# A change to a kernel

A Trainium2 kernel in raw Bass. Each change is traced through the code before it is run; then its result is given, and at the end why.

## The inputs

The reference program's inputs, by name, type and shape:

~~~text
x: float32 [1250, 768]
src: int32 [20000]
dst: int32 [20000]
L0_gnn_W1: float32 [1024, 768]
L0_gnn_att_src1: float32 [8, 128]
L0_gnn_att_dst1: float32 [8, 128]
L0_gnn_b1: float32 [1024]
L0_gnn_W2: float32 [768, 1024]
L0_gnn_att_src2: float32 [1, 768]
L0_gnn_att_dst2: float32 [1, 768]
L0_gnn_b2: float32 [768]
L0_mix_ln1_g: float32 [768]
L0_mix_ln1_b: float32 [768]
L0_mix_qkv_w: float32 [768, 2304]
L0_mix_qkv_b: float32 [2304]
L0_mix_w_orf: float32 [12, 64, 384]
L0_mix_proj_w: float32 [768, 768]
L0_mix_proj_b: float32 [768]
L0_mix_ln2_g: float32 [768]
L0_mix_ln2_b: float32 [768]
L0_mix_fc1_w: float32 [768, 3072]
L0_mix_fc1_b: float32 [3072]
L0_mix_fc2_w: float32 [3072, 768]
L0_mix_fc2_b: float32 [768]
L0_ffn_P: float32 [8, 768, 16]
L0_ffn_C: float32 [8, 64, 16]
L0_ffn_W1: float32 [8, 64, 16, 32]
L0_ffn_b1: float32 [8, 64, 32]
L0_ffn_W2: float32 [8, 64, 32, 16]
L0_ffn_b2: float32 [8, 64, 16]
L0_ffn_G1: float32 [128, 256]
L0_ffn_g1b: float32 [256]
L0_ffn_G2: float32 [256, 768]
L0_ffn_g2b: float32 [768]
L1_gnn_W1: float32 [768, 768]
L1_gnn_a_src1: float32 [8, 96]
L1_gnn_a_dst1: float32 [8, 96]
L1_gnn_b1: float32 [768]
L1_gnn_W2: float32 [768, 768]
L1_gnn_a_src2: float32 [1, 768]
L1_gnn_a_dst2: float32 [1, 768]
L1_gnn_b2: float32 [768]
L1_mix_W_qkv: float32 [768, 2304]
L1_mix_W_proj: float32 [768, 768]
L1_mix_b_proj: float32 [768]
L1_mix_gamma: float32 [768]
L1_mix_beta: float32 [768]
L1_mix_random_features: float32 [256, 64]
L1_ffn_w_in: float32 [512, 768]
L1_ffn_g_in: float32 [768]
L1_ffn_w_out: float32 [768, 256]
L1_ffn_g_out: float32 [256]
~~~

## The kernel

This version passes the check below. Parts that the changes do not touch are left out, as marked.

~~~python
from contextlib import ExitStack, contextmanager
import numpy as np
import concourse.bass as bass
from concourse import mybir
F32 = mybir.dt.float32
BF16 = mybir.dt.bfloat16
F32R = mybir.dt.float32r
F16 = mybir.dt.float16
I32 = mybir.dt.int32
I16 = mybir.dt.int16
ACT = mybir.ActivationFunctionType
ALU = mybir.AluOpType
AX = mybir.AxisListType
N = 1250
E = 20000
D = 768
NT = 10
TP = N // NT
KB = D // 128
# ... lines 20 to 28 left out
ES, ER, EM, EH = 8, 16, 64, 32
# ... lines 30 to 68 left out
def split_tile(dve, full, parts, t, split):
    cols = slice(t * TP, (t + 1) * TP)
# ... lines 71 to 73 left out
def edge_stage(nc, ident, src, dst, lower, key_off, key_val, adj_d):
    with Stage(nc, "edge") as S:
# ... lines 76 to 95 left out
        with nc.Block() as block:
# ... lines 97 to 124 left out
            def _(dve):
# ... lines 126 to 130 left out
                steps_done.done(dve.scalar_tensor_tensor(out=key[:], in0=endf[:, 0, :], scalar=float(N),
                                                         in1=endf[:, 1, :], op0=ALU.mult, op1=ALU.add))
# ... lines 133 to 135 left out
                def set_diag(i):
                    if i >= 2:
                        dve.wait_ge(bc_done, i - 1)
                    dve.tensor_tensor(diag[:, i % 2], ident[0:TP, 0:TP].unsqueeze(1).to_broadcast([TP, EB, TP]),
                                      key[:, i * EB:(i + 1) * EB].unsqueeze(2).to_broadcast([TP, EB, TP]),
                                      ALU.mult).then_inc(diag_done, 1)
                set_diag(0)
                for i in range(steps):
                    cols = slice(i * EB, (i + 1) * EB)
# ... lines 145 to 153 left out
                    dve.tensor_tensor(below[:], eq[:], lowb[:].unsqueeze(1).to_broadcast([TP, EB, TP]),
                                      ALU.mult).then_inc(cmp_done, 1)
# ... lines 156 to 164 left out
                steps_done.done(dve.tensor_tensor(key_val[:], cnt[:], first[:], ALU.mult))
                steps_done.wait()
                steps_done.done(dve.tensor_tensor(offf[:], offf[:], first[:], ALU.mult))
# ... lines 168 to 177 left out
def norm_stage(nc, name, ident, eps, x_d, add_d, bias_d, sum_d, normed_d, gain_cols, shift_cols, yT):
    parts = isinstance(yT, tuple)
    second = gain_cols is not None
    with Stage(nc, name) as S:
        x = S.sb("x", [TP, NT, D])
        add = S.sb("add", [TP, NT, D]) if add_d is not None else None
# ... lines 184 to 198 left out
        with nc.Block() as block:
            @block.sync
            def _(sp):
                n_stored = 0
                for h in range(2):
                    rows = slice(h * half, (h + 1) * half)
                    sp.dma_start(x[:, rows, :], tokens(x_d)[:, rows, :]).then_inc(x_ld[h], 16)
# ... lines 206 to 219 left out
                if n_stored:
                    sp.wait_ge(stored, 16 * n_stored)
            @block.vector
            def _(dve):
                steps_done = Chain(dve, chain)
                steps_done.done(dve.memset(epst[:], eps))
                if add_d is not None:
                    dve.wait_ge(add_ld, 32)
                for t in range(NT):
                    if t % half == 0:
                        dve.wait_ge(x_ld[t // half], 16)
                    if add_d is not None:
                        steps_done.done(dve.tensor_tensor(add[:, t, :], add[:, t, :], bias[:], ALU.add))
                        steps_done.wait()
                        steps_done.done(dve.tensor_tensor(add[:, t, :], add[:, t, :], x[:, t, :], ALU.add))
                        steps_done.wait()
                        dve.tensor_copy(x[:, t, :], add[:, t, :]).then_inc(sum_ready, 1)
                        dve.wait_ge(sum_ready, t + 1)
                    for k in range(2):
                        steps_done.done(dve.bn_stats(stats[:, t, k, :], x[:, t, k * 384:(k + 1) * 384]))
                    steps_done.wait()
                    dve.bn_aggr(mv[:, 0, t, :], stats[:, t, :, :]).then_inc(var_ready, 1)
                def normalise(r, signal):
                    dve.wait_ge(std_ready, r + 1)
                    steps_done.done(dve.reciprocal(rstd[:, r, :], std[:, r, :]))
                    steps_done.wait()
                    dve.wait_ge(var_ready, (r + 1) * NT)
                    for t in range(NT):
                        ins = dve.tensor_scalar(x[:, t, :], x[:, t, :], mv[:, r, t, 0:1], rstd[:, r, t:t + 1],
                                                ALU.subtract, ALU.mult)
                        ins.then_inc(signal, 1)
                if second:
                    normalise(0, normed)
                    for t in range(NT):
                        dve.wait_ge(normed, t + 1)
                        for k in range(2):
                            steps_done.done(dve.bn_stats(stats[:, t, k, :], x[:, t, k * 384:(k + 1) * 384]))
                        steps_done.wait()
                        dve.bn_aggr(mv[:, 1, t, :], stats[:, t, :, :]).then_inc(var_ready, 1)
                    if normed_d is not None:
                        dve.wait_ge(stored, 16)
                    normalise(1, final)
                else:
                    normalise(0, normed)
                if parts:
                    for t in range(NT):
                        dve.wait_ge(kept, t + 1)
                        split_tile(dve, full[:, t % 2], yT, t, split)
            @block.scalar
            def _(act):
                for r in range(2 if second else 1):
                    act.wait_ge(chain, 1)
                    act.wait_ge(var_ready, (r + 1) * NT)
                    act.activation(std[:, r, :], mv[:, r, :, 1], ACT.Sqrt, bias=epst[:, 0:1]).then_inc(std_ready, 1)
                if second:
                    act.wait_ge(cols_ld, 32)
                for t in range(NT):
                    act.wait_ge(turned, t + 1)
                    if parts and t >= 2:
                        act.wait_ge(split, 2 * t - 2)
                    tile = full[:, t % 2] if parts else yT[:, :, t * TP:(t + 1) * TP]
                    if second:
                        for kb in range(KB):
                            ins = act.activation(tile[:, kb, :], tps[:, t % 2, kb * 128:kb * 128 + TP], ACT.Identity,
                                                 scale=cols[:, 0, kb:kb + 1], bias=cols[:, 1, kb:kb + 1])
                    else:
                        ins = act.copy(tile, tps[:, t % 2, 0:KB * 128].rearrange("p (kb n) -> p kb n", kb=KB)[:, :, 0:TP])
                    ins.then_inc(kept, 1)
            @block.tensor
            def _(pe):
                for t in range(NT):
                    pe.wait_ge(final if second else normed, t + 1)
                    if t >= 2:
                        pe.wait_ge(kept, t - 1)
                    for kb in range(KB):
                        ins = pe.transpose(tps[:, t % 2, kb * 128:kb * 128 + TP], x[:, t, kb * 128:(kb + 1) * 128],
                                           ident[0:TP, 0:TP])
                    ins.then_inc(turned, 1)
def performer_stage(nc, name, y_parts, w_d, bias_cols, vbias_d, feat_d, per_head, m, scale, eps, out_d, edges=None, scan=None):
    mb_n = m // 128
# ... lines 300 to 305 stand in the diff
    with Stage(nc, name) as S:
        w = S.sb("w", [128, 2, KB, 128])
        qk_parts = [S.sb(f"qk_{s}", [128, 2, KB, 128], F32R) for s in ("hi", "lo")]
        v_parts = [S.sb(f"v_{s}", [128, 2, KB, 128], F32R) for s in ("hi", "lo")]
        feat = S.sb("feat", [128, 2, 2, m])
        qs = S.sb("qs", [128, 2, N])
        ks = S.sb("ks", [128, 2, N])
        v = S.sb("v", [TP, NT, 4, vw])
        kphi = S.sb("kphi", [TP, 2, NT, m])
        qphi = S.sb("qphi", [128, 2, mb_n, N])
        ktv = S.sb("ktv", [128, 2, mb_n, vw])
        den = S.sb("den", [TP, NT])
        rden = S.sb("rden", [TP, NT])
        o = S.sb("o", [TP, NT, 128])
        lnm = S.sb("lnm", [128, 1])
        wide = S.ps("wide", [128, 5, 512])
        proj = wide[:, 0:3, :].rearrange("p b n -> p (b n)")
        ktv_ps = S.ps("ktv_ps", [128, 512])
        o_ps = S.ps("o_ps", [128, 2, 512])
        feat_ld = [S.sem("feat_ld0"), S.sem("feat_ld1")]
        w_ld, w_high, w_split, o_st = S.sem("w_ld"), S.sem("w_high"), S.sem("w_split"), S.sem("o_st")
        bias_ld, const_set = S.sem("bias_ld"), S.sem("const_set")
        proj_done, plain_done, square_done, v_proj, v_done = (S.sem(s) for s in (
            "proj_done", "plain_done", "square_done", "v_proj", "v_done"))
        phi_done, exp_done, ktv_done, ktv_kept, o_done, o_kept, chain = (S.sem(s) for s in (
            "phi_done", "exp_done", "ktv_done", "ktv_kept", "o_done", "o_kept", "chain"))
        added = S.sem("added")
        o_tiles = [(0, 0, 7), (1, 7, 3)]
        biased = bias_cols is not None
        bcols = S.sb("bcols", [128, 12]) if biased else None
        vbias = S.sb("vbias", [TP, D]) if biased else None
        passes = ((0, 1), (1, 0), (0, 0))
        scan = MaxScan(S, *scan, slots=1) if scan is not None else None
        with nc.Block() as block:
            if scan is not None:
                @block.gpsimd
                def _(pool):
                    scan.load(pool)
            if edges is not None:
                @block.gpsimd
                def _(pool):
                    add_edges(nc, pool, edges[0], edges[1], added, edges[2])
            @block.sync
            def _(sp):
                sp.nop().then_inc(o_st, 16)
                if biased:
                    sp.dma_start(bcols[:], bias_cols).then_inc(bias_ld, 16)
                    sp.dma_start(vbias[:], row_bcast(vbias_d, TP)).then_inc(bias_ld, 16)
                def load_w(c0, c1):
                    for k, c in enumerate((c0, c1)):
                        sp.dma_start(w[:, k], kblocks(w_d)[:, :, bass.ds(c, 128)]).then_inc(w_ld, 16)
                def load_qk(g):
                    load_w(g * 128, g * 128 + D)
                def load_v(i):
                    load_w(i * 256 + 2 * D, i * 256 + 2 * D + 128)
                def load_features(g, u):
                    for x in range(2):
                        f = feat_d[bass.ds(g * 2 + x, 1), :, :].rearrange("a c m -> (a c) m") if per_head else feat_d
                        sp.dma_start(feat[64 * x:64 * x + 64, u, x, :], f).then_inc(feat_ld[u], 16)
                def store(g):
                    sp.wait_ge(o_kept, g * 4 + 5)
                    sp.dma_start(tokens(out_d)[:, :, bass.ds(g * 128, 128)], o[:]).then_inc(o_st, 16)
                load_v(0)
                sp.wait_ge(w_split, 1)
                load_qk(0)
                load_features(0, 0)
                load_features(1, 1)
                sp.wait_ge(w_split, 2)
                load_qk(1)
                with sp.Fori(0, HP // 2 - 1) as i:
                    sp.wait_ge(w_split, i * 3 + 3)
                    load_v(i + 1)
                    sp.wait_ge(o_done, i * 4 + 1)
                    load_features(i * 2 + 2, 0)
                    store(i * 2)
                    sp.wait_ge(w_split, i * 3 + 4)
                    load_qk(i * 2 + 2)
                    sp.wait_ge(w_split, i * 3 + 5)
                    load_qk(i * 2 + 3)
                    sp.wait_ge(o_done, i * 4 + 3)
                    load_features(i * 2 + 3, 1)
                    store(i * 2 + 1)
                store(HP - 2)
                store(HP - 1)
                sp.wait_ge(o_st, 16 * HP + 16)
            @block.tensor
            def _(pe):
                pe.wait_ge(const_set, 6)
                with pe.Fori(0, HP // 2) as i:
                    for u in range(2):
                        g = i * 2 + u
                        pe.wait_ge(exp_done, g * (2 * n_phi) + 1)
                        if u == 0:
                            pe.wait_ge(w_split, i * 3 + 1)
                            for t in range(NT):
                                for kb in range(KB):
                                    for n, (yp, wp) in enumerate(passes):
                                        ins = pe.matmul(wide[0:TP, t // 2, t % 2 * 256:t % 2 * 256 + 256],
                                                        y_parts[yp][:, kb, t * TP:(t + 1) * TP], v_parts[wp][:, :, kb, :],
                                                        start=(kb == 0 and n == 0), stop=(kb == KB - 1 and n == 2))
                                if t % 2 == 1:
                                    ins.then_inc(v_proj, 1)
                        pe.wait_ge(w_split, i * 3 + 2 + u)
                        for k in range(2):
                            for c, (c0, cn) in enumerate(CHUNKS):
                                if k == 1:
                                    pe.wait_ge(plain_done, g * 12 + 2 * c + 2)
                                elif u == 0:
                                    pe.wait_ge(v_done, i * 5 + c + 1)
                                for kb in range(KB):
                                    for n, (wp, yp) in enumerate(passes):
                                        ins = pe.matmul(proj[:, c0:c0 + cn], qk_parts[wp][:, k, kb, :],
                                                        y_parts[yp][:, kb, c0:c0 + cn],
# ... lines 419 to 444 stand in the diff
                                for t in range(NT):
                                    ins = pe.matmul(ktv_ps[:, mb * vw:(mb + 1) * vw],
                                                    kphi[:, x, t, mb * 128:(mb + 1) * 128], v[:, t, 2 * u + x, :],
# ... lines 448 to 454 stand in the diff
                                for t in range(t0, t0 + tn):
                                    for mb in range(mb_n):
                                        ins = pe.matmul(o_ps[0:TP, bank, (t - t0) * vw:(t - t0 + 1) * vw],
                                                        qphi[:, x, mb, t * TP:(t + 1) * TP], ktv[:, x, mb, :],
# ... lines 459 to 468 stand in the diff
                        outputs(0).then_inc(o_done, 1)
                        k_t_v(1)
                        outputs(1).then_inc(o_done, 1)
            @block.scalar
            def _(act):
                act.wait_ge(const_set, 6)
                act.nop().then_inc(exp_done, 1)
# ... lines 476 to 502 stand in the diff
            def _(dve):
                for s in (ktv_kept, o_kept):
                    dve.nop().then_inc(s, 1)
                for u in range(2):
                    dve.memset(feat[64:128, u, 0, :], -0.5 * scale).then_inc(const_set, 1)
                    dve.memset(feat[0:64, u, 1, :], -0.5 * scale).then_inc(const_set, 1)
                dve.memset(lnm[:], -0.5 * float(np.log(m))).then_inc(const_set, 1)
                dve.memset(v[:, :, :, HD:vw], 1.0).then_inc(const_set, 1)
                def split_w(parts, n):
                    dve.wait_ge(w_ld, n * 32 + 32)
                    dve.tensor_copy(parts[0][:], w[:]).then_inc(w_high, 1)
                    dve.wait_ge(w_high, n + 1)
                    dve.tensor_tensor(parts[1][:], w[:], parts[0][:].bitcast(F32), ALU.subtract).then_inc(w_split, 1)
                def pairs(i, last):
                    for b in range(NT // 2):
                        dve.wait_ge(v_proj, i * 5 + b + 1)
                        got = wide[0:TP, b, :].rearrange("p (t x c) -> p t x c", t=2, x=4)
                        to = v[:, 2 * b:2 * b + 2, :, 0:HD]
                        if biased:
                            vb = vbias[:, bass.ds(i * 256, 256)].rearrange("p (x c) -> p x c", x=4)
                            ins = dve.tensor_tensor(to, got, vb.unsqueeze(1).to_broadcast([TP, 2, 4, HD]), ALU.add)
                        else:
                            ins = dve.tensor_copy(to, got)
                        ins.then_inc(v_done, 1)
                    for u in range(2):
                        g = i * 2 + u
                        steps_done = Chain(dve, chain, g * 6)
                        for k, dest in enumerate((qs, ks)):
                            for c, (c0, cn) in enumerate(CHUNKS):
                                dve.wait_ge(proj_done, g * 6 + k * 3 + c + 1)
                                for x in range(2):
                                    rows = slice(64 * x, 64 * x + 64)
                                    if biased:
                                        ins = dve.tensor_scalar(dest[rows, x, c0:c0 + cn], proj[rows, c0:c0 + cn],
                                                                bcols[rows, bass.ds(g + k * KB, 1)], None, ALU.add)
# ... lines 538 to 543 stand in the diff
                            split_w(v_parts, i * 3 + 3)
                        if scan is not None:
                            scan.head(dve, g + 1, 0, g + 1)
                        def keep_ktv(x):
                            dve.wait_ge(ktv_done, g * 2 + x + 1)
                            dve.tensor_copy(ktv[:, x], ktv_ps[:, 0:mb_n * vw].rearrange("p (a b) -> p a b", a=mb_n)
                                            ).then_inc(ktv_kept, 1)
                        def keep_out(x):
                            dve.wait_ge(o_done, g * 2 + x + 1)
                            if x == 0:
                                dve.wait_ge(o_st, g * 16 + 16)
                            got = [o_ps[0:TP, b, 0:tn * vw].rearrange("p (t w) -> p t w", t=tn) for b, _, tn in o_tiles]
                            for (_, t0, tn), a in zip(o_tiles, got):
                                steps_done.done(dve.tensor_scalar(den[:, t0:t0 + tn], a[:, :, HD], eps, None, ALU.add))
                            steps_done.wait()
                            steps_done.done(dve.reciprocal(rden[:], den[:]))
                            steps_done.wait()
                            for (_, t0, tn), a in zip(o_tiles, got):
                                dve.tensor_tensor(o[:, t0:t0 + tn, x * HD:(x + 1) * HD], a[:, :, 0:HD],
                                                  rden[:, t0:t0 + tn].unsqueeze(2).to_broadcast([TP, tn, HD]),
                                                  ALU.mult).then_inc(o_kept, 1)
                        keep_ktv(0)
                        if u == 1 and not last:
                            split_w(qk_parts, i * 3 + 4)
                        keep_out(0)
                        keep_ktv(1)
                        keep_out(1)
                split_w(v_parts, 0)
                split_w(qk_parts, 1)
                if biased:
                    dve.wait_ge(bias_ld, 32)
                if scan is not None:
                    dve.wait_ge(scan.mask_ld, 16)
                    scan.head(dve, 0, 0, 0)
                with dve.Fori(0, HP // 2 - 1) as i:
                    pairs(i, False)
                pairs(HP // 2 - 1, True)
                if scan is not None:
                    scan.head(dve, HP + 1, 0, HP + 1)
def proj_stage(nc, name, ident, attn_d, w_d, bias_d, xn_d, x_d, sum_d, eps, gain, shift, yT, ahead=()):
    turn = yT is not None
    with Stage(nc, name) as S:
        a = S.sb("a", [TP, NT, D])
        h = S.sb("h", [TP, NT, D])
        x = S.sb("x", [TP, NT, D])
        w = S.sb("w", [128, KB, D])
        aT = S.sb("aT", [128, 2, KB, TP])
        bias = S.sb("bias", [TP, D])
        rows = S.sb("rows", [128, 2, KB if turn else D])
        stats = S.sb("stats", [TP, NT, 2, 6])
        mv = S.sb("mv", [TP, NT, 2])
        std = S.sb("std", [TP, NT])
        rstd = S.sb("rstd", [TP, NT])
        epst = S.sb("epst", [TP, 1])
        full = S.sb("full", [128, 2, KB, TP]) if turn else None
        tps = S.ps("tps", [128, 2, 1024])
        hps = S.ps("hps", [128, 2, 1024])
        split, full_ready = S.sem("split"), S.sem("full_ready")
        a_ld, xn_ld, x_ld = ([S.sem(f"{s}{half}") for half in range(2)] for s in ("a_ld", "xn_ld", "x_ld"))
        w_ld, bias_ld = S.sem("w_ld"), S.sem("bias_ld")
        rows_ld, chain = S.sem("rows_ld"), S.sem("chain")
        turned, kept, h_done, h_read, var_ready, std_ready = (S.sem(s) for s in (
            "turned", "kept", "h_done", "h_read", "var_ready", "std_ready"))
        normed, sum_ready, stored = S.sem("normed"), S.sem("sum_ready"), S.sem("stored")
        ahead_ld = S.sem("ahead_ld")
        with nc.Block() as block:
            @block.sync
            def _(sp):
                sp.dma_start(w[:], kblocks(w_d)).then_inc(w_ld, 16)
                sp.dma_start(bias[:], row_bcast(bias_d, TP)).then_inc(bias_ld, 16)
                for to, src_d, sem, half in ((a, attn_d, a_ld, 0), (h, xn_d, xn_ld, 0), (a, attn_d, a_ld, 1),
                                             (x, x_d, x_ld, 0), (h, xn_d, xn_ld, 1), (x, x_d, x_ld, 1)):
                    tiles = slice(half * NT // 2, (half + 1) * NT // 2)
                    sp.dma_start(to[:, tiles, :], tokens(src_d)[:, tiles, :]).then_inc(sem[half], 16)
                for k, r in enumerate((gain, shift)):
                    if turn:
                        sp.dma_start(rows[:, k, :], r).then_inc(rows_ld, 16)
                    else:
                        sp.dma_start(rows[0:TP, k, :], row_bcast(r, TP)).then_inc(rows_ld, 16)
                for to, src_d in ahead:
# ... lines 624 to 659 left out
            def _(act):
# ... lines 661 to 674 left out
                if turn:
                    act.wait_ge(rows_ld, 32)
                    for t in range(NT):
# ... lines 678 to 680 left out
                        for kb in range(KB):
                            ins = act.activation(full[:, t % 2, kb, :],
                                                 tps[:, t % 2, kb * 128:kb * 128 + TP], ACT.Identity,
                                                 scale=rows[:, 0, kb:kb + 1], bias=rows[:, 1, kb:kb + 1])
                        ins.then_inc(kept, 1)
            @block.vector
            def _(dve):
# ... lines 688 to 692 left out
                def project(t):
# ... lines 694 to 699 left out
                    got = hps[0:TP, t % 2, :].rearrange("p (c n) -> p c n", c=2)[:, :, 0:384]
                    dve.tensor_tensor(both, both, got, ALU.add).then_inc(h_read, 1)
# ... lines 702 to 706 left out
                def normalise(t):
# ... lines 708 to 715 left out
                    dve.tensor_scalar(dst, h[:, t, :], mv[:, t, 0:1], rstd[:, t:t + 1],
                                      ALU.subtract, ALU.mult).then_inc(normed, 1)
                    if not turn:
                        dve.wait_ge(normed, t + 1)
                        steps_done.done(dve.tensor_tensor(h[:, t, :], h[:, t, :], rows[0:TP, 0, :], ALU.mult))
                        steps_done.done(dve.tensor_tensor(x[:, t, :], x[:, t, :], rows[0:TP, 1, :], ALU.add))
# ... lines 722 to 732 left out
def dense_stage(nc, name, xT, w_d, ob_n, bias_cols, func, outT):
    with Stage(nc, name) as S:
# ... lines 735 to 738 left out
        with nc.Block() as block:
# ... lines 740 to 744 left out
            def _(pe):
                pe.wait_ge(in_ld, 32)
                for g in range(ob_n):
                    if g >= 2:
                        pe.wait_ge(kept, g - 1)
                    for c0, cn in CHUNKS:
                        ins = pe.matmul(ps[:, g % 2, c0:c0 + cn], w[:, g, :], xT[:, c0:c0 + cn], start=True, stop=True)
# ... lines 752 to 758 left out
def fc1_stage(nc, yT, w_d, bias_cols, hidden, mask_d, rows_d, mx):
# ... lines 760 to 763 left out
    with Stage(nc, "fc1") as S:
# ... lines 765 to 771 left out
        with nc.Block() as block:
# ... lines 773 to 787 left out
            def _(pe):
                with pe.Fori(0, ob_n // 2) as i:
                    for u in range(2):
                        pe.wait_ge(w_split, i * 2 + u + 1)
                        pe.wait_ge(kept, i * 2 + u + 1)
                        for c0, cn in CHUNKS:
                            for kb in range(KB):
                                for n, (wp, yp) in enumerate(((w_hi, 1), (w_lo, 0), (w_hi, 0))):
                                    ins = pe.matmul(ps[:, u, c0:c0 + cn], wp[:, u, kb, :], yT[yp][:, kb, c0:c0 + cn],
# ... lines 797 to 850 left out
def dense_add_stage(nc, name, ident, xT, kb_n, w_d, bias_cols, sum_d, out_d, ahead=()):
    ob_n = KB
    with Stage(nc, name) as S:
# ... lines 854 to 863 left out
        with nc.Block() as block:
            @block.sync
            def _(sp):
                sp.dma_start(bias[:], bias_cols).then_inc(bias_ld, 16)
                for g in range(ob_n + 2):
                    u = g % 2
                    cols = slice(g * 128, (g + 1) * 128)
# ... lines 871 to 874 left out
                    if g >= 2:
                        old = slice((g - 2) * 128, (g - 1) * 128)
# ... lines 877 to 890 left out
            def _(pe):
# ... lines 892 to 898 left out
                for g in range(ob_n):
                    pe.wait_ge(w_ld[g % 2], 16 * (g // 2 + 1))
                    for c, (c0, cn) in enumerate(CHUNKS):
                        if g:
                            pe.wait_ge(kept, 3 * (g - 1) + c + 1)
                        for kb in range(kb_n):
                            ins = pe.matmul(ps[:, c0:c0 + cn], w[:, g % 2, kb, :], xT[:, kb, c0:c0 + cn],
# ... lines 906 to 911 left out
            def _(act):
                act.wait_ge(bias_ld, 16)
                for g in range(ob_n):
                    for c, (c0, cn) in enumerate(CHUNKS):
# ... lines 916 to 918 left out
                        act.activation(y[:, g % 2, c0:c0 + cn], ps[:, c0:c0 + cn], ACT.Identity,
# ... lines 920 to 927 left out
def mask_stage(nc, ident, adj_d, mask_d, counts_d):
    with Stage(nc, "mask") as S:
# ... lines 930 to 935 left out
        with nc.Block() as block:
# ... lines 937 to 960 left out
            def _(dve):
                for d in range(NT):
                    dve.wait_ge(turned, d + 1)
                    dve.tensor_scalar(mask[:, d, :].rearrange("p (s n) -> p s n", s=NT),
                                      tps[0:TP, d % 2, 0:NT * 128].rearrange("p (s n) -> p s n", s=NT)[:, :, 0:TP],
                                      0.0, NEG, ALU.is_equal, ALU.mult).then_inc(kept, 1)
def gat_project_stage(nc, name, ident, x_d, k, act_kind, bias_d, w_d, heads, width, asrc_d, adst_d, h, a_s, a_d, rows_d,
# ... lines 968 to 973 left out
    with Stage(nc, name) as S:
# ... lines 975 to 982 left out
        rows = S.sb("rows", [heads * NT, TP])
# ... lines 984 to 997 left out
        with nc.Block() as block:
            @block.sync
            def _(sp):
# ... lines 1001 to 1019 left out
                sp.dma_start(rows_d[0:heads * N].rearrange("(a n) -> a n", n=TP), rows[:]).then_inc(stored, 16)
# ... lines 1021 to 1029 left out
            def _(pe):
# ... lines 1031 to 1042 left out
                for t in range(NT):
# ... lines 1044 to 1048 left out
                    for c in range(2):
                        cols = slice(c * half, (c + 1) * half)
                        for kb in range(kb_n):
                            if t == 0 and c == 0:
                                pe.wait_ge(w_split, kb + 1)
                            for n, (xp, wp) in enumerate(((xT_hi, w_lo), (xT_lo, w_hi), (xT_hi, w_hi))):
# ... lines 1055 to 1062 left out
            def _(act):
                def keep_h(t):
                    act.wait_ge(h_done, t + 1)
                    for c in range(2):
                        got = hps[0:TP, t % 2, c * 512:c * 512 + half].rearrange("p (h c) -> p h c", h=hh)
                        to = h[:, t, c * hh:(c + 1) * hh, 0:width] if heads > 1 else h[:, t, :, c * half:(c + 1) * half]
                        ins = act.copy(to, got)
# ... lines 1070 to 1092 left out
                act.copy(rows[:], tps[0:heads * NT, 0, 0:TP]).then_inc(rows_kept, 1)
            @block.vector
            def _(dve):
                steps_done = Chain(dve, chain)
                def terms(t):
                    dve.wait_ge(h_kept, t + 1)
                    for r, to in enumerate((a_s, a_d)):
                        steps_done.done(dve.tensor_tensor(
                            prod[:, r, :].rearrange("p (h c) -> p h c", h=heads), h[:, t, :, 0:width],
                            att[:, r, :].rearrange("p (h c) -> p h c", h=heads), ALU.mult))
                    steps_done.wait()
                    for r, to in enumerate((a_s, a_d)):
# ... lines 1105 to 1142 left out
    def __init__(self, S, mask, rows_d, heads, mx, room=None, slots=2):
# ... lines 1144 to 1180 left out
def gat_shift_stage(nc, name, ident, heads, a_s, a_d, mx, a_s02, shift_d, scan=None):
    with Stage(nc, name) as S:
        m = S.sb("m", [TP, heads, NT])
        shift = S.sb("shift", [TP, 2, heads, NT])
        rows = S.sb("rows", [heads * NT, 2, TP])
# ... lines 1186 to 1189 left out
        with nc.Block() as block:
            @block.sync
            def _(sp):
# ... lines 1193 to 1195 left out
                sp.dma_start(shift_d[:, 0:heads * N].rearrange("r (a n) -> a r n", n=TP), rows[:]).then_inc(stored, 16)
                sp.wait_ge(stored, 16)
            @block.vector
            def _(dve):
# ... lines 1200 to 1205 left out
                steps_done.done(dve.tensor_scalar(a_s02[:], a_s[:], 0.2, None, ALU.mult))
                steps_done.wait()
                steps_done.done(dve.scalar_tensor_tensor(out=m[:], in0=mx[:], scalar=0.2, in1=mx[:],
                                                         op0=ALU.mult, op1=ALU.max))
                steps_done.wait()
                dve.tensor_tensor(shift[:, 0], a_d[:], m[:], ALU.subtract).then_inc(shift_ready, 1)
                dve.scalar_tensor_tensor(out=shift[:, 1], in0=a_d[:], scalar=0.2, in1=m[:],
                                         op0=ALU.mult, op1=ALU.subtract).then_inc(shift_ready, 1)
                for r in range(2):
                    dve.wait_ge(turned, r + 1)
                    dve.tensor_copy(rows[:, r, :], tps[0:heads * NT, r, 0:TP]).then_inc(kept, 1)
# ... lines 1217 to 1222 left out
def gat_attend_stage(nc, name, adj, heads, width, h, a_s, a_s02, shift_d, out_d, h_d=None):
# ... lines 1224 to 1227 left out
    with Stage(nc, name) as S:
# ... lines 1229 to 1251 left out
        with nc.Block() as block:
            @block.sync
            def _(sp):
# ... lines 1255 to 1266 left out
                def store(k, u, c0):
                    sp.dma_start(tokens(out_d)[:, :, bass.ds(c0, per)], o[:, u]).then_inc(o_st[u], 16)
                if heads == 1:
                    for k, c0 in enumerate(starts):
                        sp.wait_ge(o_kept, 4 * (k + 3))
                        store(k, k % 2, c0)
# ... lines 1273 to 1296 left out
            def _(dve):
                dve.nop().then_inc(p_done, 2)
                dve.nop().then_inc(o_kept, 8)
                def normalise(hd, k, u):
# ... lines 1301 to 1308 left out
                    got = [ops[0:TP, u, b, 0:tn * w].rearrange("p (t w) -> p t w", t=tn) for b, (_, tn) in enumerate(banks)]
                    if k == 0:
                        for (t0, tn), a in zip(banks, got):
# ... lines 1312 to 1315 left out
                    for (t0, tn), a in zip(banks, got):
                        dve.tensor_tensor(o[:, u, t0:t0 + tn, :], a[:, :, 0:per],
                                          rden[:, t0:t0 + tn].unsqueeze(2).to_broadcast([TP, tn, per]),
                                          ALU.mult).then_inc(o_kept, 1)
                def weights(hd, before=None):
                    for s in range(NT):
# ... lines 1322 to 1327 left out
                        dve.scalar_tensor_tensor(out=p[:, s, :], in0=e1[:, s % 2, :], scalar=1.0, in1=adj[:, s, :],
                                                 op0=ALU.min, op1=ALU.mult).then_inc(p_done, 1)
# ... lines 1330 to 1340 left out
            def _(pe):
                def block_sums(hd, k, c0, u):
# ... lines 1343 to 1346 left out
                    elif k >= 2:
                        pe.wait_ge(o_kept, (k + 1) * 4)
                    for s in range(NT):
# ... lines 1350 to 1352 left out
                        rhs = h[:, s, bass.ds(hd, 1), c0:c0 + w]
                        for b, (t0, tn) in enumerate(banks):
# ... lines 1355 to 1362 left out
                def body(hd, u):
                    for k, c0 in enumerate(starts):
                        block_sums(hd, k, c0, u if heads > 1 else k % 2)
                pe.nop().then_inc(p_used, NT)
                loop(pe, body)
def router_stage(nc, ident, xT, p_d, c_d, w1_d, b1_d, z_parts_d, w1_parts_d, b1_parts_d, w_parts_d, wT):
    sm = ES * EM
    with Stage(nc, "router") as S:
# ... lines 1371 to 1391 left out
        diff, exp_done, chosen, turned, w_kept = (S.sem(s) for s in ("diff", "exp_done", "chosen", "turned", "w_kept"))
        chain, z_split, w_split, w1_split, b1_split, stored, pchain = (S.sem(s) for s in (
            "chain", "z_split", "w_split", "w1_split", "b1_split", "stored", "pchain"))
        with nc.Block() as block:
# ... lines 1396 to 1427 left out
            def _(pe):
                pe.wait_ge(p_ld, 16)
                for c0, cn in CHUNKS:
                    for kb in range(KB):
                        ins = pe.matmul(zps[:, c0:c0 + cn], pw[:, kb, :], xT[:, kb, c0:c0 + cn],
# ... lines 1433 to 1452 left out
            def _(act):
                act.wait_ge(z_done, 1)
                act.copy(zT[:], zps[:, 0:N]).then_inc(z_kept, 1)
                def keep_scores(t):
                    act.wait_ge(s_done, t + 1)
                    if t >= 2:
                        act.wait_ge(exp_done, t - 1)
                    act.copy(raw[:, t % 2, 0].rearrange("p s m -> p (s m)"), sps[0:TP, t % 2, :]).then_inc(s_kept, 1)
                keep_scores(0)
                for t in range(NT):
# ... lines 1463 to 1467 left out
                    act.activation(e[:, t % 2], raw[:, t % 2], ACT.Exp).then_inc(exp_done, 1)
# ... lines 1469 to 1472 left out
            def _(dve):
# ... lines 1474 to 1476 left out
                for t in range(NT):
# ... lines 1478 to 1491 left out
                    dve.wait_ge(exp_done, t + 1)
# ... lines 1493 to 1500 left out
                    dve.tensor_tensor(wgt[:, u, :].rearrange("p (s m) -> p s m", s=ES), e[:, u, 0],
                                      rtot[:].unsqueeze(2).to_broadcast([TP, ES, EM]), ALU.mult).then_inc(chosen, 1)
# ... lines 1503 to 1514 left out
                dve.tensor_scalar(w16[:, 1], rest[:], 4096.0, None, ALU.mult).then_inc(w_split, 1)
def expert_stage(nc, z_parts_d, w1_parts_d, b1_parts_d, w_parts_d, spread_d, w2_d, b2_d, wT, comb_d):
# ... lines 1517 to 1520 left out
    with Stage(nc, "expert") as S:
# ... lines 1522 to 1541 left out
        with nc.Block() as block:
            @block.sync
            def _(sp):
# ... lines 1545 to 1548 left out
                def load(s, u):
                    rows = bass.ds(s * ER, ER)
                    for k, (a, b) in enumerate(NPART):
                        sp.dma_start(z[k * ER:(k + 1) * ER, u, :], z_parts_d[a, rows, :]).then_inc(in_ld[u], 16)
                        sp.dma_start(w1[k * ER:(k + 1) * ER, u, :], w1_parts_d[b, rows, :]).then_inc(in_ld[u], 16)
# ... lines 1554 to 1577 left out
            def _(pe):
# ... lines 1579 to 1581 left out
                with pe.Fori(0, ES // 2) as i:
                    base = i * (2 * steps)
                    def hidden(q):
                        u, c, ch, j, c0, cn = at(q)
# ... lines 1586 to 1588 left out
                        pe.matmul(hps[:, q % 3, 0:cn], w1[0:ZK, u, j * 128:(j + 1) * 128], z[0:ZK, u, c0:c0 + cn],
                                  start=True, stop=True).then_inc(h_done, 1)
                        pe.wait_ge(wgel_done, base + q + 1)
                        pe.matmul(wps[:, q % 3, 0:cn], spread[:, j, :], wp[:, u, c0:c0 + cn],
# ... lines 1593 to 1595 left out
                    for q0 in range(0, 2 * steps, EG):
                        u, c, ch, j0, c0, cn = at(q0)
# ... lines 1598 to 1601 left out
                        if j0 == 0:
                            pe.matmul(cps[0:32, ch % 2, 0:cn], b2[:, u, :], wT[:, bass.ds(i, 1), c0:c0 + cn],
                                      start=True, stop=False, tile_position=(0, 0), skip_group_check=True)
                        pe.wait_ge(wgel_done, base + q0 + EG + 3)
                        for e in range(EG):
                            j = j0 + e
                            pe.matmul(cps[32 * e:32 * e + 32, ch % 2, 0:cn],
                                      w2[:, u, j:j + 2, :].rearrange("p j r -> p (j r)"), wgel[:, (q0 + e) % W, 0:cn],
# ... lines 1610 to 1612 left out
            def _(act):
                act.nop().then_inc(gel_done, 3)
                with act.Fori(0, ES // 2) as i:
                    base = i * (2 * steps)
                    for q in range(2 * steps):
                        u, c, ch, j, c0, cn = at(q)
                        act.wait_ge(h_done, base + q + 1)
                        act.wait_ge(wgel_done, base + q + 1)
                        act.activation(gel[:, q % 3, 0:cn], hps[:, q % 3, 0:cn], ACT.Gelu_apprx_tanh).then_inc(gel_done, 1)
            @block.vector
            def _(dve):
# ... lines 1624 to 1630 left out
                with dve.Fori(0, ES // 2) as i:
                    base = i * (2 * steps)
                    def keep_sums(ch):
                        u, c = ch // 3, ch % 3
                        c0, cn = chunk[c]
# ... lines 1636 to 1638 left out
                        dve.tensor_copy(comb[:, u, c0:c0 + cn], cps[:, ch % 2, 0:cn]).then_inc(comb_kept, 1)
                    for q in range(2 * steps):
                        u, c, ch, j, c0, cn = at(q)
# ... lines 1642 to 1647 left out
                        dve.tensor_tensor(wgel[:, q % W, 0:cn], gel[:, q % 3, 0:cn], wps[:, q % 3, 0:cn],
                                          ALU.mult).then_inc(wgel_done, 1)
# ... lines 1650 to 1676 left out
def bitlinear_stage(nc, ident, x_d, add_d, bias_d, win_d, wout_d, gin_d, gout_d, out_d):
# ... lines 1678 to 1680 left out
    with Stage(nc, "bit") as S:
# ... lines 1682 to 1719 left out
        with nc.Block() as block:
# ... lines 1721 to 1734 left out
            def _(pe):
# ... lines 1736 to 1739 left out
                for r, wq in enumerate((winq, woutq)):
                    kb_n, cols = layers[r][1], layers[r][2]
                    cs = cols // 2
                    for t in range(NT):
# ... lines 1744 to 1754 left out
                        elif n >= 2:
# ... lines 1756 to 1762 left out
            def _(act):
# ... lines 1764 to 1766 left out
                for r in range(2):
                    width = (D, H)[r]
                    for t in range(NT):
                        act.wait_ge(normed if r == 0 else y_ready, t + 1)
                        act.activation(junk[:, r, 0:width], xn[:, t, :] if r == 0 else y[:, t, :], ACT.Square,
# ... lines 1772 to 1790 left out
            def _(dve):
# ... lines 1792 to 1797 left out
                for k, wt in enumerate((win, wout)):
                    dve.tensor_reduce(wabs[:, k:k + 1], wt[:], AX.XY, ALU.add, apply_absolute_value=True).then_inc(wsum_done, 1)
                dve.wait_ge(wmean_done, 1)
                for k, (_, kb_n, cols) in enumerate(layers):
                    steps_done.done(dve.tensor_scalar(wmean[:, k:k + 1], mps[:, k:k + 1], 1.0 / (kb_n * 128 * cols), 1e-5,
                                                      ALU.mult, ALU.max))
# ... lines 1804 to 1806 left out
                for k, (wt, wq) in enumerate(((win, winq), (wout, woutq))):
                    steps_done.done(dve.tensor_scalar(wt[:], wt[:], wscale[:, k:k + 1], ROUND, ALU.mult, ALU.add))
# ... lines 1809 to 1827 left out
                for t in range(NT):
                    dve.tensor_scalar(xn[:, t, :], x[:, t, :], mv[:, t, 0:1], rstd[:, 0, t:t + 1],
                                      ALU.subtract, ALU.mult).then_inc(normed, 1)
                dve.wait_ge(normed, NT)
                dve.wait_ge(g_ld, 32)
                for r in range(2):
                    rows, gain = ((xn, gin), (y, gout))[r]
# ... lines 1835 to 1838 left out
                    for t in range(NT):
                        steps_done.done(dve.scalar_tensor_tensor(out=rows[:, t, :], in0=rows[:, t, :],
                                                                 scalar=rstd[:, 1 + r, t:t + 1], in1=gain[:],
                                                                 op0=ALU.mult, op1=ALU.mult))
                    steps_done.wait()
                    steps_done.done(dve.tensor_reduce(amax[:, r, :], rows[:], AX.X, ALU.max, apply_absolute_value=True))
# ... lines 1845 to 1848 left out
                    steps_done.done(dve.tensor_scalar(back[:, r, :], amax[:, r, :], wmean[0:TP, r:r + 1], 1.0 / 127.0,
                                                      ALU.mult, ALU.mult))
                    steps_done.wait()
                    steps_done.done(dve.tensor_scalar(ascale[:, r, :], ascale[:, r, :], 127.0, None, ALU.mult))
                    steps_done.wait()
                    def read_product(t):
                        n = r * NT + t
                        if r == 0:
                            dve.wait_ge(sig_done, t + 1)
                            ins = dve.scalar_tensor_tensor(out=y[:, t, :], in0=ups[0:TP, n % 2, 0:H],
                                                           scalar=back[:, 0, t:t + 1], in1=sig[:, t % 2, :],
                                                           op0=ALU.mult, op1=ALU.mult)
                            ins.then_inc(y_ready, 1)
                        else:
                            dve.wait_ge(up_done, n + 1)
                            got = ups[0:TP, n % 2, :].rearrange("p (c n) -> p c n", c=2)[:, :, 0:D // 2]
                            both = x[:, t, :].rearrange("p (c n) -> p c n", c=2)
                            dve.scalar_tensor_tensor(out=both, in0=got, scalar=back[:, 1, t:t + 1], in1=both,
                                                     op0=ALU.mult, op1=ALU.add).then_inc(out_ready, 1)
                    for t in range(NT):
                        n = r * NT + t
                        steps_done.done(dve.tensor_scalar(rows[:, t, :], rows[:, t, :], ascale[:, r, t:t + 1], ROUND,
                                                          ALU.mult, ALU.add))
                        steps_done.wait()
                        steps_done.done(dve.tensor_scalar(rows[:, t, :], rows[:, t, :], ROUND, 127.0, ALU.subtract, ALU.min))
# ... lines 1874 to 1876 left out
                        dve.tensor_scalar(q[:, n % 2, 0:width], rows[:, t, :], -128.0, None, ALU.max).then_inc(q_ready, 1)
# ... lines 1878 to 2016 left out
~~~

## The check

Each version is built for the chip and then run in the instruction-level simulator with its race detector on. The run must end, and the outputs must be finite and agree with the reference within bounds. A version can fail by a data race, a semaphore race, a deadlock, NaN or inf, wrong values, a read of memory that it has not written, or a refusal by the build. The simulator fills memory that was never written with NaN and refuses most reads of bytes that still belong to an earlier tile. The race detector takes semaphore waits and drains, with what follows from them, as order. Queue order serves between TensorE's matmuls and transposes, except in the row-tile case below; on another engine it does not order a compute instruction's write after an earlier compute instruction's read, whatever the distance. It also counts as data races, when nothing orders them, two engines on one PSUM bank and 32-partition quadrant, reads included; two matmuls from different row tiles of one tiling mode into one bank and quadrant; and two Pool instructions in which different Q7 cores both read or both write the same 16 partitions, the cores being counted from each operand's start partition. A wait on an engine's compute instruction covers its earlier compute instructions. Most reads of SBUF or PSUM bytes last written under another tensor's name are refused, padding included.

## Change 1, to the kernel above

~~~diff
--- before.py
+++ after.py
@@ -300,6 +300,7 @@
     per = 512 // m
     n_k = NT // per
     n_phi = n_k + 3 * mb_n
+    Q0, K0 = (0, n_k + n_phi), (3 * mb_n, n_phi)
     phi_banks = [3, 4, 0, 1, 2]
     ring = len(phi_banks)
     vw = HD + 1
@@ -419,26 +420,28 @@
                                                         start=(kb == 0 and n == 0), stop=(kb == KB - 1 and n == 2))
                                 ins.then_inc(proj_done, 1)
                         def features(j, products):
-                            if j >= ring:
+                            if 2 <= j < ring:
+                                pe.wait_ge(plain_done, g * 12 + 6 + 2 * (j - 1))
+                            elif j >= ring:
                                 pe.wait_ge(exp_done, g * (2 * n_phi) + j - ring + 2)
                             for out, lhsT, rhs in products:
                                 ins = pe.matmul(out, lhsT, rhs, start=True, stop=True)
                             ins.then_inc(phi_done, 1)
                         def k_features(x):
                             for n in range(n_k):
-                                j = x * n_phi + n
+                                j = K0[x] + n
                                 features(j, [(wide[0:TP, phi_banks[j % ring], y * m:(y + 1) * m],
                                               ks[:, x, (n * per + y) * TP:(n * per + y + 1) * TP], feat[:, u, x, :])
                                              for y in range(per)])
                         def q_features(x):
-                            j = x * n_phi + n_k
+                            j = Q0[x]
                             for mb in range(mb_n):
                                 for c0, cn in CHUNKS:
                                     features(j, [(wide[:, phi_banks[j % ring], 0:cn],
                                                   feat[:, u, x, mb * 128:(mb + 1) * 128], qs[:, x, c0:c0 + cn])])
                                     j += 1
                         def k_t_v(x):
-                            pe.wait_ge(exp_done, g * (2 * n_phi) + x * n_phi + n_k + 1)
+                            pe.wait_ge(exp_done, g * (2 * n_phi) + K0[x] + n_k + 1)
                             pe.wait_ge(v_done, i * 5 + 5)
                             pe.wait_ge(ktv_kept, g * 2 + x + 1)
                             for mb in range(mb_n):
@@ -448,7 +451,7 @@
                                                     start=(t == 0), stop=(t == NT - 1))
                             ins.then_inc(ktv_done, 1)
                         def outputs(x):
-                            pe.wait_ge(exp_done, g * (2 * n_phi) + (x + 1) * n_phi + 1)
+                            pe.wait_ge(exp_done, g * (2 * n_phi) + Q0[x] + 3 * mb_n + 1)
                             pe.wait_ge(ktv_kept, g * 2 + x + 2)
                             pe.wait_ge(o_kept, g * 4 + 2 * x + 1)
                             for bank, t0, tn in o_tiles:
@@ -459,10 +462,10 @@
                                                         start=(mb == 0), stop=(mb == mb_n - 1))
                             return ins
                         pe.wait_ge(feat_ld[u], i * 32 + 32)
-                        pe.wait_ge(plain_done, g * 12 + 12)
-                        pe.wait_ge(square_done, g * 4 + 4)
+                        pe.wait_ge(square_done, g * 12 + 6)
+                        q_features(0)
+                        pe.wait_ge(square_done, g * 12 + 12)
                         k_features(0)
-                        q_features(0)
                         k_features(1)
                         k_t_v(0)
                         q_features(1)
@@ -476,27 +479,22 @@
                 with act.Fori(0, HP // 2) as i:
                     for u in range(2):
                         g = i * 2 + u
-                        for k, dest in enumerate((qs, ks)):
-                            for x in range(2):
-                                rows, other = slice(64 * x, 64 * x + 64), slice(64 - 64 * x, 128 - 64 * x)
-                                act.wait_ge(plain_done, g * 12 + k * 6 + 6)
-                                act.activation(dest[other, x, :], dest[rows, x, :], ACT.Square).then_inc(square_done, 1)
                         def exps(j, out, in_, parts):
                             act.wait_ge(phi_done, g * (2 * n_phi) + j + 1)
                             act.activation(out, in_, ACT.Exp, bias=lnm[0:parts, 0:1], scale=scale).then_inc(exp_done, 1)
                         def k_exps(x):
                             for n in range(n_k):
-                                j = x * n_phi + n
+                                j = K0[x] + n
                                 got = wide[0:TP, phi_banks[j % ring], 0:per * m].rearrange("p (y m) -> p y m", y=per)
                                 exps(j, kphi[:, x, n * per:(n + 1) * per, :], got, TP)
                         def q_exps(x):
-                            j = x * n_phi + n_k
+                            j = Q0[x]
                             for mb in range(mb_n):
                                 for c0, cn in CHUNKS:
                                     exps(j, qphi[:, x, mb, c0:c0 + cn], wide[:, phi_banks[j % ring], 0:cn], 128)
                                     j += 1
+                        q_exps(0)
                         k_exps(0)
-                        q_exps(0)
                         k_exps(1)
                         q_exps(1)
             @block.vector
@@ -538,6 +536,11 @@
                                     else:
                                         ins = dve.tensor_copy(dest[rows, x, c0:c0 + cn], proj[rows, c0:c0 + cn])
                                     ins.then_inc(plain_done, 1)
+                                dve.wait_ge(plain_done, g * 12 + k * 6 + 2 * c + 2)
+                                for x in range(2):
+                                    rows, other = slice(64 * x, 64 * x + 64), slice(64 - 64 * x, 128 - 64 * x)
+                                    got = dest[rows, x, c0:c0 + cn]
+                                    dve.tensor_tensor(dest[other, x, c0:c0 + cn], got, got, ALU.mult).then_inc(square_done, 1)
                         if u == 0:
                             split_w(qk_parts, i * 3 + 2)
                         elif not last:
~~~

### Trace

1. The diff, hunk by hunk.
- `Q0, K0` are new start indices in the feature ring.
- `features` gains a `plain_done` wait for 2 <= j < ring, on PSUM `wide` banks 0-2. `k_features` and `q_features` use the new j.
- `k_t_v` and `outputs` get new `exp_done` thresholds.
- On the tensor queue, the entry waits on `plain_done` and `square_done` become `square_done` at g*12+6, then `q_features(0)`, then g*12+12, then `k_features(0)`.
- On the scalar queue, the Square block is removed and `q_exps(0)` moves ahead of `k_exps(0)`.
- On the vector queue, a `plain_done` wait and two squares are added per (k, chunk), on `qs`/`ks` and `square_done`.

2. Do the indices tile the ring in issue order? Take m = 256: per = 2, n_k = 5, mb_n = 2, n_phi = 11, so Q0 = (0, 16) and K0 = (6, 11).
- The tensor queue issues q0 as j = 0..5, k0 as 6..10, k1 as 11..15 and q1 as 16..21. That is 22 = 2*n_phi.
- The scalar queue runs `q_exps(0)`, `k_exps(0)`, `k_exps(1)`, `q_exps(1)` with the same j, and each waits for `phi_done` at g*22+j+1.
- Both sides index `phi_banks[j % ring]` with the same j. The order is consistent.

3. `exp_done` thresholds, with the initial nop counting one.
- `k_t_v(0)` waits for 6+5+1 = 12, which is the nop plus j = 0..10, so the `kphi` x=0 half is complete.
- `k_t_v(1)` waits for 11+5+1 = 17, which covers j through 15.
- `outputs(0)` waits for 0+6+1 = 7, covering j = 0..5.
- `outputs(1)` waits for 16+6+1 = 23, covering j through 21.
- The same numbers add g*22 in later trips. For g = 5 the last is 133 = 1+6*22. These are exact.

4. Is bank reuse in the ring safe? For j >= 5 the wait is g*22+j-3, which is the nop plus the exps up to j-5. At j = 5 (bank 3) it is g*22+2, so exp 0 has finished reading bank 3. At j = 21 it is g*22+18, so exp 16 is done; 16 % 5 = 21 % 5 = 1. Closed.

5. May j = 2, 3, 4 write banks 0, 1, 2 while the vector engine still reads `proj` for k = 1?
- `CHUNKS` is left out, but three chunks of 1250 columns, each matmul inside one 512-column bank of `proj`, force breaks at 512 and 1024. Chunk c is therefore bank c.
- The vector engine adds two `plain_done` per chunk, so k = 1 chunk c is complete at g*12+6+2*(c+1).
- With c = j-2 the wait `g * 12 + 6 + 2 * (j - 1)` gives +8, +10 and +12. These match exactly.
- The Trainium skill's PSUM page makes two engines on one bank and quadrant a collision even for reads, so this wait matters. It covers both 64-row halves of the chunk.

6. May j = 0 and 1 write banks 3 and 4 without a new wait?
- Their earlier readers are the previous group's exps and, at u = 0, the v copies for b = 3 and 4.
- The exps are covered by `pe.wait_ge(exp_done, g * (2 * n_phi) + 1)` at the group's start, since that value counts all g*22 earlier exps and the nop.
- For the v copies, the projection's own waits on `v_done` go up to i*5+3. The entry wait is `square_done` at g*12+6, however, and the vector engine issues all five v copies before any square of that g. A wait on an engine's compute instruction covers its earlier compute instructions, so all five copies are covered.
- The vector engine may still read banks 0-2 for k = 1 at that moment, and those are different banks.

7. Are the bytes of `qs` ready for `q_features(0)`? It reads all 128 partitions of `qs[:, 0, ...]`: 64 plain rows and 64 squared rows. The k = 0 pass makes 3 chunks times 2 = 6 squares, so `square_done` = g*12+6 means all of `qs` is squared, and the plain writes precede the squares. `ks` is read only after g*12+12. In trip g = 0 the counts are 6 and 12; for g = 5 they are 66 and 72. Every producer of `square_done` is the vector queue, because the scalar block that incremented it is gone. The semaphore has one ordered source.

8. The new vector instructions. `got = dest[rows, x, c0:c0 + cn]` is read twice and `dest[other, x, ...]` is written.
- The read follows `dve.wait_ge(plain_done, g * 12 + k * 6 + 2 * c + 2)`. At k = 0, c = 0 that is +2, and at k = 1, c = 2 it is +12. Both halves of that chunk are complete, so the read-after-write the skill's VectorE page warns of is covered by a semaphore.
- Is it legal? Both SBUF inputs are the same slice, so they start in the same quadrant, and the two-quadrant hang does not apply. The output starts 64 partitions away, on a quadrant boundary, with 64 partitions; that page's held rule treats an output quadrant separately from the inputs' and only delays the start. The data is fp32 in SBUF with equal shapes.
- Do reads and writes overlap? For x = 0 the read is rows 0-63 and the write rows 64-127 of plane 0. For x = 1 they swap in plane 1. They are disjoint.

9. Write after read inside the vector queue: the plain copy of group g+1 overwrites `dest[rows]`, which the square of g read, and queue order does not count. The copy waits for `proj_done` at (g+1)*6+k*3+c+1. The tensor queue issues that projection after its wait for `square_done` at g*12+12 in group g. The chain square, `square_done`, projection, `proj_done`, copy orders it. It equally orders the square of g+1 after the square of g, a write after a write.

10. Write after read against the tensor engine: `q_features(1)` of g reads `qs` late. The copy and square of g+1 wait for `proj_done` of g+1, whose matmuls follow every feature matmul of g on the tensor queue. The skill's TensorE page says matmuls complete in program order. The same chain covers `ks`.

11. Waits lost with the Square block: the scalar queue no longer waits for `plain_done`. Its remaining reads are `wide` after `phi_done`, plus `lnm` behind `const_set`. Does `q_exps(0)` of g+1 overwrite `qphi` too soon? It waits for `phi_done` (g+1)*22+1, raised by a feature matmul issued after `outputs(1)` of g. Ordered.

12. Does the new order deadlock? The tensor queue issues all six projection chunks before `square_done`. The vector queue needs only `proj_done` and its own `plain_done` to make plains and squares. The k = 1 projection needs plain k = 0, which precedes the squares of the same chunk. At j = 4 the wait for +12 depends on projections already issued. Exps need only `phi_done`. Later, `keep_ktv(0)` needs `ktv_done` from `k_t_v(0)`, which needs exps through j = 10; nothing circles back. `scan.head` is left out but keeps its place and arguments.

13. Feature reload: `load_features(i * 2 + 2, 0)` waits for `o_done` i*4+1, raised by `outputs(0)` of u = 0, after `q_features(1)` and both `k_features`. The tile is no longer read then. Name reuse of `got`, `rows` and `other` in `pairs` hits no closure: `keep_out` binds its own `got`, and `keep_ktv` takes x as a parameter. Values: x*x by multiply replaces Square, so the mathematics is unchanged.

14. Weighing: no step left an open fault. The riskiest new access is the write of `wide` banks 0-2 by j = 2..4 while k = 1 evacuation runs, closed by `pe.wait_ge(plain_done, g * 12 + 6 + 2 * (j - 1))`. Next is banks 3 and 4 against the v copies, closed by the `square_done` wait at g*12+6. The remaining doubt lies in omitted lines. The forecast is that the version passes.

Verdict before the run: it passes the check (chance of passing: 92 in 100).

### Result

The version passed the check.

## Why change 1 passed

A near version failed with a data race:

~~~text
PsumBankConflict: PSUM bank conflict (core 0): PE WRITE(perf0_wide) and the earlier DVE READ(perf0_wide) both use PSUM bank 0, partitions 0-31, and nothing orders them: the earlier instruction is DVE instruction #221 and engine PE is only synchronized with DVE instructions through #220.
[cut]
~~~

From that version to this one:

~~~diff
--- before.py
+++ after.py
@@ -421,5 +421,7 @@
                                 ins.then_inc(proj_done, 1)
                         def features(j, products):
-                            if j >= ring:
+                            if 2 <= j < ring:
+                                pe.wait_ge(plain_done, g * 12 + 6 + 2 * (j - 1))
+                            elif j >= ring:
                                 pe.wait_ge(exp_done, g * (2 * n_phi) + j - ring + 2)
                             for out, lhsT, rhs in products:
~~~

The easiest place to break is the early start of `q_features(0)`. The feature ring uses `phi_banks = [3, 4, 0, 1, 2]`, so j = 2, 3, 4 write banks 0, 1, 2, which `proj` also occupies.

The tensor queue now starts features after `pe.wait_ge(square_done, g * 12 + 6)`. That count covers the vector work of k = 0 only. The vector engine may still be copying the k = 1 projection out of those banks.

The near version lacks the `2 <= j < ring` branch. Its message names a PE write and an earlier DVE read on bank 0, partitions 0-31. PE is synchronized through #220 and the read is #221. The pair is likely the j = 2 matmul and the first k = 1, x = 0 plain copy, issued just after the last k = 0 square.

The added wait asks for `plain_done` g*12+8, +10 and +12 at j = 2, 3, 4. Each value counts both halves of k = 1 chunks 0, 1 and 2, so each bank is free before its write.

The deciding rule, in the check and the Trainium skill's PSUM page, is that two engines on one bank and quadrant conflict, reads included. Banks 3 and 4 are safe because the previous group's exps are covered by the `exp_done` wait at the group's start, and at u = 0 all five v copies precede the squares that the entry wait counts.

On a chip. No chip run of this version is shown, and a pass in the simulator leaves that open.

The trace in hindsight. The forecast was right. Step 5 decided it: it found the bank overlap and recounted the wait as +8, +10, +12, which is the protection the near version lacks. Step 6 correctly separated banks 3 and 4.



Step 5 inferred the chunk breaks because `CHUNKS` is left out; the message's bank 0 agrees with that. Step 2 took m = 256 by assumption, and the use of g = 5 as the last trip rests on `HP`, which is left out. Step 12 left `scan.head` unread. The pass settles those doubts for the simulator only.

To carry over. When a coarse entry wait is weakened so that a PSUM ring starts earlier, list every bank of the first lap with its last reader on another engine, and check that a remaining wait covers that exact read.
